# A change to a kernel

A Trainium2 kernel in Tile for eight cores. Each change is traced through the code before it is run; then its result is given, and at the end why.

## The inputs

From the reference program:

~~~python
kernel_name = 'mk_conv_preact_d2_conv_nchw1024_r4_b82f04'
~~~

The reference program's inputs, by name, type and shape, before any split over the cores:

~~~text
x: bfloat16 [16, 256, 16, 16]
L0_conv_cheb: bfloat16 [3, 256, 256]
L0_conv_Theta: bfloat16 [3, 16, 16]
L0_conv_W1: bfloat16 [16]
L0_conv_W2: bfloat16 [16, 16]
L0_conv_W3: bfloat16 [16]
L0_conv_b_s: bfloat16 [1, 256, 256]
L0_conv_V_s: bfloat16 [256, 256]
L0_conv_U1: bfloat16 [256]
L0_conv_U2: bfloat16 [16, 256]
L0_conv_U3: bfloat16 [16]
L0_conv_b_e: bfloat16 [1, 16, 16]
L0_conv_V_e: bfloat16 [16, 16]
L0_conv_tw: bfloat16 [16, 16, 1, 3]
L0_conv_tb: bfloat16 [16]
L0_conv_rw: bfloat16 [16, 16]
L0_conv_rb: bfloat16 [16]
L0_conv_gamma: bfloat16 [16]
L0_conv_beta: bfloat16 [16]
L1_conv_gate_w: bfloat16 [8, 256]
L1_conv_w1: bfloat16 [8, 256, 256]
L1_conv_w2: bfloat16 [8, 256, 256]
L1_conv_w3: bfloat16 [8, 256, 256]
~~~

## The kernel

This version passes the check below.

~~~python
from contextlib import ExitStack
from concourse import bass, mybir
F32 = mybir.dt.float32
F32R = mybir.dt.float32r
I32 = mybir.dt.int32
BF = mybir.dt.bfloat16
FP16 = mybir.dt.float16
ALU = mybir.AluOpType
AF = mybir.ActivationFunctionType
AX = mybir.AxisListType
NB = 2
def input_shard_spec():
    return {"x": (("core_a", "core_b", "hbm"), None, None, None)}
def kernel(tc, ins, outs):
    nc = tc.nc
    out = outs[0][:]
    L0 = lambda n: ins["L0_conv_" + n][:]
    L1 = lambda n: ins["L1_conv_" + n][:]
    V, S, G, T = nc.vector, nc.scalar, nc.gpsimd, nc.tensor
    with ExitStack() as es_:
        cp = es_.enter_context(tc.sbuf_pool(name="const", bufs=1))
        wp = es_.enter_context(tc.sbuf_pool(name="work", bufs=1))
        pp = es_.enter_context(tc.psum_pool(name="ps", bufs=1))
        es_.enter_context(tc.manual_schedule(engines={mybir.EngineType.Pool}))
        ordered = ExitStack()
        ordered.enter_context(tc.manual_schedule(engines={mybir.EngineType.PE, mybir.EngineType.Activation, mybir.EngineType.DVE}))
        def ct(shape, dt=F32, name=None):
            return cp.tile(shape, dt, name=name)
        def ps(shape, dt=F32, name="psa", tag="a"):
            return pp.tile(shape, dt, name=name, tag=tag, bufs=1 if tag[0] == "o" else 2)
        xs = ct([128, 4, 256], BF, "xs")
        xv = ins["x"][:].rearrange("b (c p) f t -> p b c (f t)", p=128)
        unat = ct([17, 256], BF, "unat")
        wsm = ct([16, 130], BF, "wsm")
        nc.sync.dma_start(out=xs[:, 0:2, :], in_=xv[:, 0])
        nc.scalar.dma_start(out=xs[:, 2:4, :], in_=xv[:, 1])
        nc.sync.dma_start(out=unat[0:1, :], in_=L0("U1").unsqueeze(0))
        nc.scalar.dma_start(out=unat[1:17, :], in_=L0("U2"))
        nc.sync.dma_start(out=wsm[:, 80:81], in_=L0("U3").unsqueeze(1))
        nc.scalar.dma_start(out=wsm[:, 64:80], in_=L0("W2"))
        nc.sync.dma_start(out=wsm[:, 81:82], in_=L0("W3").unsqueeze(1))
        nc.scalar.dma_start(out=wsm[:, 0:48].rearrange("f (k o) -> f k o", k=3), in_=L0("Theta").rearrange("k f o -> f k o"))
        nc.sync.dma_start(out=wsm[:, 48:64], in_=L0("rw").rearrange("o f -> f o"))
        nc.sync.dma_start(out=wsm[:, 82:130].rearrange("c (o d) -> c o d", d=3), in_=L0("tw")[:, :, 0, :].rearrange("o c d -> c o d"))
        ve_n = ct([16, 16], BF, "ve_n")
        nc.sync.dma_start(out=ve_n[:], in_=L0("V_e"))
        tbrb = ct([2, 16], BF, "tbrb")
        nc.sync.dma_start(out=tbrb[0:1, :], in_=L0("tb").unsqueeze(0))
        nc.sync.dma_start(out=tbrb[1:2, :], in_=L0("rb").unsqueeze(0))
        be_n = ct([16, 16], BF, "be_n")
        nc.sync.dma_start(out=be_n[:], in_=L0("b_e")[0])
        w1c = ct([16, 1], BF, "w1c")
        nc.sync.dma_start(out=w1c[:], in_=L0("W1").unsqueeze(1))
        bs_n = ct([128, 2, 256], BF, "bs_n")
        nc.sync.dma_start(out=bs_n[:], in_=L0("b_s")[0].rearrange("(c p) m -> p c m", p=128))
        vsT = ct([128, 2, 256], BF, "vsT")
        nc.sync.dma_start_transpose(out=vsT[:], in_=L0("V_s"))
        chb = ct([128, 6, 256], BF, "chb")
        nc.sync.dma_start(out=chb[:], in_=L0("cheb").rearrange("k (c p) n -> p (k c) n", p=128))
        gate_n = ct([8, 256], BF, "gate_n")
        nc.sync.dma_start(out=gate_n[:], in_=L1("gate_w"))
        gb = ct([128, 2, 16], BF, "gb")
        nc.sync.dma_start(out=gb[:, 0, :], in_=L0("gamma").unsqueeze(0).to_broadcast([128, 16]))
        nc.sync.dma_start(out=gb[:, 1, :], in_=L0("beta").unsqueeze(0).to_broadcast([128, 16]))
        w1T = ct([128, 2, 2048], BF, "w1T")
        w3T = ct([128, 2, 2048], BF, "w3T")
        w2T = ct([128, 2, 2048], BF, "w2T")
        for q in range(4):
            for dst, nm in ((w1T, "w1"), (w3T, "w3"), (w2T, "w2")):
                nc.sync.dma_start_transpose(
                    out=dst[:, :, q * 512 : (q + 1) * 512],
                    in_=L1(nm)[2 * q : 2 * q + 2].rearrange("e a b -> (e a) b"),
                )
        idf = ct([128, 128], F32, "idf")
        V.memset(idf[:], 1.0)
        wu = ct([128, 512], BF, "wu")
        V.memset(wu[:], 1.0)
        idb = ct([128, 128], BF, "idb")
        def warm(n, lhsT):
            pw = ps([128, 512], tag="c")
            for i in range(n):
                T.matmul(pw[:], lhsT=lhsT, rhs=wu[:], start=(i == 0), stop=(i == n - 1))
        warm(7, wu[:, 0:128])
        g16 = ct([128, 16, 8], F32, "g16")
        V.memset(g16[:], 1.0 / 16)
        rep = ct([16, 16, 8], BF, "rep")
        V.memset(rep[:], 1.0)
        mh = ct([128, 4], F32, "mh")
        V.memset(mh[:], -0.5)
        ones2 = ct([2, 128], BF, "ones2")
        V.memset(ones2[:], 1.0)
        G.affine_select(out=idf[:], in_=idf[:], pattern=[[-1, 128]], compare_op=ALU.is_equal, fill=0.0, base=0, channel_multiplier=1)
        G.affine_select(out=g16[:], in_=g16[:], pattern=[[-8, 16], [0, 8]], compare_op=ALU.is_ge, fill=0.0, base=0, channel_multiplier=1)
        G.affine_select(out=g16[:], in_=g16[:], pattern=[[8, 16], [0, 8]], compare_op=ALU.is_ge, fill=0.0, base=7, channel_multiplier=-1)
        G.affine_select(out=rep[:], in_=rep[:], pattern=[[-1, 16], [0, 8]], compare_op=ALU.is_equal, fill=0.0, base=0, channel_multiplier=1)
        g16f = g16[:].rearrange("p a b -> p (a b)")
        repf = rep[:].rearrange("a b c -> a (b c)")
        V.tensor_copy(idb[:], idf[:])
        m8 = ct([128, 8], F32, "m8")
        V.tensor_reduce(out=m8[:], in_=idf[:].rearrange("p (f t) -> p t f", t=8), axis=AX.X, op=ALU.add)
        sel = ct([128, 16], F32, "sel")
        V.tensor_reduce(out=sel[:], in_=idf[:].rearrange("p (f t) -> p f t", t=8), axis=AX.X, op=ALU.add)
        mk16 = ct([128, 2, 16], F32, "mk16")
        G.memset(mk16[:], 0.0)
        G.tensor_copy(mk16[:, 0, 0:8], m8[:])
        G.tensor_copy(mk16[:, 1, 8:16], m8[:])
        R = ct([16, 2, 16, 8], F32, "R")
        G.tensor_copy(R[:], idf[0:16, 0:16].rearrange("p (h t) -> p h t", h=2).unsqueeze(2).to_broadcast([16, 2, 16, 8]))
        def gn_coefs(st, n, name, tag="a", hook=None):
            V.tensor_tensor(out=st[:, :, :, 0], in0=st[:, :, :, 1], in1=st[:, :, :, 1], op=ALU.mult)
            pg = ps([128, n, 2, 3], tag=tag)
            T.matmul(pg[:], lhsT=g16f, rhs=st[:], start=True, stop=True)
            if hook is not None:
                hook()
            gm = ct([128, n, 3], F32, name + "gm")
            V.tensor_reduce(out=gm[:], in_=pg[:].rearrange("p n i v -> p n v i"), axis=AX.X, op=ALU.add)
            va = ct([128, n], F32, name + "va")
            V.tensor_tensor(out=va[:], in0=gm[:, :, 1], in1=gm[:, :, 1], op=ALU.mult)
            V.scalar_tensor_tensor(out=va[:], in0=gm[:, :, 2], scalar=1.0 / 128, in1=va[:], op0=ALU.mult, op1=ALU.subtract)
            V.scalar_tensor_tensor(out=va[:], in0=gm[:, :, 0], scalar=1e-5, in1=va[:], op0=ALU.add, op1=ALU.add)
            rs = ct([128, n], F32, name + "rs")
            G.tensor_tensor(out=rs[:], in0=va[:], in1=mh[:, 0:n], op=ALU.pow)
            nb = ct([128, n], F32, name + "nb")
            V.scalar_tensor_tensor(out=nb[:], in0=gm[:, :, 1], scalar=-1.0, in1=rs[:], op0=ALU.mult, op1=ALU.mult)
            return rs, nb
        st1 = ct([128, 4, 2, 3], F32, "st1")
        for q in range(4):
            V.bn_stats(out=st1[:, q].rearrange("p a b -> p (a b)"), in_=xs[:, q, :])
        pt = ps([128, 2, 128], BF, "pt", tag="m")
        for c in range(2):
            T.transpose(pt[:, c, 0:17], unat[:, c * 128 : (c + 1) * 128], idb[0:17, 0:17])
        ug = ct([128, 2, 17], F32, "ug")
        S.copy(ug[:], pt[:, :, 0:17])
        wd = ct([128, 128], BF, "wd")
        def hook():
            V.tensor_scalar(out=wd[:], in0=idf[:], scalar1=st1[:, 0, 0, 0:1], scalar2=None, op0=ALU.mult)
            warm(8, wd[:])
        rs1, nb1 = gn_coefs(st1, 4, "g1", hook=hook)
        xn = ct([128, 4, 2, 16, 8], F32, "xn")
        for q, hs, eng in ((0, slice(0, 2), V), (1, slice(0, 2), S), (2, slice(0, 2), V), (3, slice(0, 1), S), (3, slice(1, 2), V)):
            src = xs[:, q, :].rearrange("p (f h t) -> p h f t", f=16, h=2)[:, hs]
            if eng is V:
                V.tensor_scalar(out=xn[:, q, hs], in0=src, scalar1=rs1[:, q : q + 1], scalar2=nb1[:, q : q + 1], op0=ALU.mult, op1=ALU.add)
            else:
                S.activation(out=xn[:, q, hs], in_=src, func=AF.Identity, scale=rs1[:, q : q + 1], bias=nb1[:, q : q + 1])
        pr = ps([128, 160], tag="m")
        T.matmul(pr[:, 0:130], lhsT=repf, rhs=wsm[:], start=True, stop=True)
        rp = ct([128, 130], F32, "rp")
        V.tensor_copy(rp[:], pr[:, 0:130])
        w2r = rp[:, 64:80]
        w3r = rp[:, 81:82]
        u3I = ct([128, 8], F32, "u3I")
        G.tensor_scalar(out=u3I[:], in0=m8[:], scalar1=rp[:, 80:81], scalar2=None, op0=ALU.mult)
        tB = ct([128, 64, 8], F32R, "tB")
        G.tensor_tensor(out=tB[:], in0=rp[:, 0:64].unsqueeze(2).to_broadcast([128, 64, 8]), in1=m8[:].unsqueeze(1).to_broadcast([128, 64, 8]), op=ALU.mult)
        pt2 = ps([16, 64], BF, "pt2", tag="m")
        T.transpose(pt2[:, 0:16], ve_n[:], idb[0:16, 0:16])
        veT = ct([16, 16], F32, "veT")
        S.activation(out=veT[:], in_=pt2[:, 0:16], func=AF.Copy, scale=0.5)
        dg0 = ct([16, 17], F32, "dg0")
        G.tensor_copy(dg0[:, 0:16], idf[0:16, 0:16])
        G.tensor_copy(dg0[:, 16:17], w1c[:])
        Mc = ct([128, 2, NB, 48], F32, "Mc")
        G.memset(Mc[:], 0.0)
        idw = ct([128, 384], BF, "idw")
        G.memset(idw[:], 0.0)
        G.tensor_copy(idw[:, 128:256], idf[:])
        vsb = ct([128, 2, 256], F32R, "vsb")
        G.tensor_scalar(out=vsb[:], in0=vsT[:], scalar1=0.5, scalar2=None, op0=ALU.mult)
        eband = ct([128, 26], F32, "eband")
        G.memset(eband[:], 0.0)
        G.tensor_copy(eband[:, 9:17], m8[:])
        twB = ct([128, 2, 16, 16], F32R, "twB")
        twt = ct([128, 3, 2, 16, 16], F32, "twt")
        for dt in range(3):
            for h in range(2):
                o0 = 8 - 8 * h + dt
                G.tensor_tensor(
                    out=twt[:, dt, h],
                    in0=rp[:, 82:130].rearrange("p (o d) -> p o d", d=3)[:, :, dt : dt + 1].to_broadcast([128, 16, 16]),
                    in1=eband[:, o0 : o0 + 16].unsqueeze(1).to_broadcast([128, 16, 16]),
                    op=ALU.mult,
                )
        G.tensor_tensor(out=twt[:, 0], in0=twt[:, 0], in1=twt[:, 1], op=ALU.add)
        G.tensor_tensor(out=twB[:], in0=twt[:, 0], in1=twt[:, 2], op=ALU.add)
        idh = ct([128, 128], BF, "idh")
        G.tensor_scalar(out=idh[:], in0=idf[:], scalar1=0.5, scalar2=None, op0=ALU.mult)
        gbf = ct([128, 2, 16], F32, "gbf")
        G.tensor_scalar(out=gbf[:, 0, :], in0=gb[:, 0, :], scalar1=16.0, scalar2=None, op0=ALU.mult)
        G.tensor_copy(gbf[:, 1, :], gb[:, 1, :])
        xb = ct([128, 64, 16], F32, "xb")
        for b in range(NB):
            G.tensor_tensor(
                out=xb[:, 32 * b : 32 * b + 32],
                in0=xs[:, 2 * b : 2 * b + 2].rearrange("p c (o t) -> p (c o) t", t=16),
                in1=gbf[:, 1, :].unsqueeze(1).to_broadcast([128, 32, 16]),
                op=ALU.add,
            )
        X = ct([128, NB, 2, 2, 3, 128], F32R, "X")
        pys = {}
        tbr16 = ct([2, 16, 16], BF, "tbr16")
        V.tensor_copy(tbr16[:], tbrb[:].unsqueeze(2).to_broadcast([2, 16, 16]))
        tBf = tB[:].rearrange("p a b -> p (a b)")
        pxs = {}
        def th_pe(i, dummies=0):
            b, c, h = i // 4, (i // 2) % 2, i % 2
            px = ps([128, 512], tag=f"o{h}")
            for _ in range(dummies):
                T.matmul(px[:], lhsT=idb[:], rhs=wu[:], start=True, stop=True)
            T.matmul(px[:, 0:384], lhsT=xh[:, b, h, c * 128 : (c + 1) * 128], rhs=tBf[:, 0:384], start=True, stop=True)
            pxs[i] = px
        def th_cp(i, eng=None):
            b, c, h = i // 4, (i // 2) % 2, i % 2
            dst = X[:, b, c, h].rearrange("p a b -> p (a b)")
            if eng is V:
                V.tensor_copy(dst, pxs[i][:, 0:384])
            else:
                S.copy(dst, pxs[i][:, 0:384])
        def res_pe(b):
            for c in range(2):
                pys[b, c] = ps([128, 256], tag=f"o{c}")
                T.matmul(pys[b, c][:], lhsT=ones2[:], rhs=tbr16[:].rearrange("p a b -> p (a b)"), start=True, stop=False)
                for h in range(2):
                    T.matmul(
                        pys[b, c][:].rearrange("p (o t) -> p o t", t=16)[:, :, 8 * h : 8 * h + 8],
                        lhsT=xh[:, b, h, c * 128 : (c + 1) * 128], rhs=tB[:, 48:64, :], start=False, stop=False,
                    )
        xnf = xn[:].rearrange("p q h f t -> p q h (f t)")
        pP = ps([128, NB, 2, 17])
        for b in range(NB):
            for h in range(2):
                for c in range(2):
                    T.matmul(pP[:, b, h], lhsT=xnf[:, 2 * b + c, h], rhs=ug[:, c, 0:17], start=(c == 0), stop=(c == 1))
        xT = ct([128, NB, 2, 256], F32, "xT")
        xh = ct([128, NB, 2, 256], F32R, "xh")
        pTs = []
        def transposes(b):
            pT = ps([128, 2, 256], tag="c")
            for h in range(2):
                for c in range(2):
                    T.transpose(pT[:, h, c * 128 : (c + 1) * 128], xnf[:, b * 2 + c, h], idf[:])
            pTs.append(pT)
        transposes(0)
        Ps = ct([128, NB * 2, 17], F32, "Ps")
        S.copy(Ps[:], pP[:].rearrange("p b h j -> p (b h) j"))
        D = ct([128, 2, NB, 16], F32, "D")
        V.tensor_tensor(
            out=D[:],
            in0=mk16[:].unsqueeze(2).to_broadcast([128, 2, NB, 16]),
            in1=pP[:].rearrange("p b h j -> p h b j")[:, :, :, 0:1].to_broadcast([128, 2, NB, 16]),
            op=ALU.mult,
        )
        pG = ps([16, 2, NB, 16], tag="m")
        for h in range(2):
            T.matmul(pG[:, 1], lhsT=sel[:], rhs=D[:, h], start=(h == 0), stop=(h == 1))
        for b in range(NB):
            for h in range(2):
                T.matmul(pG[:, 0, b, h * 8 : h * 8 + 8], lhsT=Ps[:, 2 * b + h, 1:17], rhs=u3I[:], start=True, stop=True)
        transposes(1)
        S.copy(xh[:, 0], pTs[0][:])
        GL = ct([16, 2, NB, 16], F32, "GL")
        V.tensor_copy(GL[:], pG[:])
        V.tensor_copy(xT[:, 0], pTs[0][:])
        S.copy(xh[:, 1], pTs[1][:])
        pc = ps([16, NB, 16])
        for b in range(NB):
            T.matmul(pc[:, b], lhsT=be_n[:], rhs=idb[0:16, 0:16], start=True, stop=False)
            T.matmul(pc[:, b], lhsT=GL[:, 0, b], rhs=GL[:, 1, b], start=False, stop=True)
        pw = ps([128, 512], tag="o1")
        for i in range(2):
            T.matmul(pw[:], lhsT=idb[:], rhs=wu[:], start=(i == 0), stop=(i == 1))
        te = ct([16, NB, 16], F32, "te")
        S.activation(out=te[:], in_=pc[:], func=AF.Tanh, scale=0.5)
        pd = ps([16, NB, 16], tag="m")
        T.matmul(pd[:], lhsT=veT[:], rhs=te[:], start=True, stop=True)
        th_pe(0, 2)
        mx = ct([16, NB], F32, "mx")
        V.tensor_reduce(out=mx[:], in_=pd[:], axis=AX.X, op=ALU.max, negate=True)
        th_pe(1)
        ee = ct([16, NB, 16], F32, "ee")
        zz = ct([16, NB], F32, "zz")
        for b in range(NB):
            S.activation(out=ee[:, b], in_=pd[:, b], func=AF.Exp, bias=mx[:, b : b + 1], accum_out=zz[:, b : b + 1])
        rz = ct([16, NB], F32, "rz")
        V.reciprocal(rz[:], zz[:])
        dg = ct([16, NB, 17], F32, "dg")
        V.tensor_tensor(out=dg[:], in0=dg0[:].unsqueeze(1).to_broadcast([16, NB, 17]), in1=rz[:].unsqueeze(2).to_broadcast([16, NB, 17]), op=ALU.mult)
        V.tensor_copy(xT[:, 1], pTs[1][:])
        th_cp(0)
        p2 = ps([16, NB, 17])
        for b in range(NB):
            T.matmul(p2[:, b], lhsT=ee[:, b], rhs=dg[:, b], start=True, stop=True)
        EZ = ct([16, NB, 17], F32, "EZ")
        V.tensor_copy(EZ[:], p2[:])
        pe = ps([128, 2, NB, 17], tag="m")
        for h in range(2):
            T.matmul(pe[:, h], lhsT=R[:, h].rearrange("p f t -> p (f t)"), rhs=EZ[:], start=True, stop=True)
        th_pe(2, 1)
        V.tensor_tensor(
            out=Mc[:, :, :, 0:16].rearrange("p h b j -> p (h b) j"),
            in0=w2r.unsqueeze(1).to_broadcast([128, 4, 16]),
            in1=pe[:].rearrange("p h b j -> p (h b) j")[:, :, 16:17].to_broadcast([128, 4, 16]),
            op=ALU.mult,
        )
        S.activation(out=Mc[:, :, :, 32:48].rearrange("p h b j -> p (h b) j"), in_=pe[:].rearrange("p h b j -> p (h b) j")[:, :, 0:16], func=AF.Copy, scale=w3r)
        th_cp(1, V)
        lr = ct([16, NB, 2, 256], F32, "lr")
        th = ct([128, NB, 2, 256], F32R, "th")
        es = ct([128, NB, 2, 256], F32R, "es")
        dgz = ct([128, NB, 2, 128], F32R, "dgz")
        sm_ = ct([128, NB, 2], F32, "smx")
        sz = ct([128, NB, 2], F32, "sz")
        rZ = ct([128, NB, 2], F32, "rZ")
        A = ct([128, NB, 3, 2, 256], F32R, "A")
        sg = ct([128, NB, 2, 256], F32R, "sg")
        yr = ct([128, NB, 32, 16], F32, "yr")
        ysq = ct([128, NB, 32, 16], F32, "ysq")
        x1 = ct([128, 4, 256], F32, "x1")
        xg = ct([128, 2, NB, 256], F32, "xg")
        xgb = ct([128, 2, NB, 256], BF, "xgb")
        cbb = ct([128, NB, 2, 8], BF, "cbb")
        tg = ("a", "c")
        pfs, pSs, pEs, pos = {}, {}, {}, {}
        def pf_pe(b):
            pfs[b] = ps([48, 256], tag=tg[b])
            for h in range(2):
                T.matmul(pfs[b][:], lhsT=Mc[:, h, b], rhs=xT[:, b, h], start=(h == 0), stop=(h == 1))
        def pf_cp(b):
            S.copy(lr[:, b, 0], pfs[b][0:16, :])
            V.tensor_copy(lr[:, b, 1], pfs[b][32:48, :])
        def pq(b, c):
            pq_ = ps([128, 256], tag=tg[b])
            for n in range(2):
                T.matmul(pq_[:], lhsT=bs_n[:, n, c * 128 : (c + 1) * 128], rhs=idw[:, 128 - 128 * n : 384 - 128 * n], start=(n == 0), stop=False)
            T.matmul(pq_[:], lhsT=lr[:, b, 1, c * 128 : (c + 1) * 128], rhs=lr[:, b, 0], start=False, stop=True)
            S.activation(out=th[:, b, c], in_=pq_[:], func=AF.Tanh, scale=0.5)
        def S_pe(b, j):
            for kt in range(2):
                if j == 0:
                    pSs[b, kt] = ps([128, 256], tag=tg[b])
                T.matmul(pSs[b, kt][:], lhsT=vsb[:, j, kt * 128 : (kt + 1) * 128], rhs=th[:, b, j], start=(j == 0), stop=(j == 1))
        def S_max(b, kt):
            V.tensor_reduce(out=sm_[:, b, kt : kt + 1], in_=pSs[b, kt][:], axis=AX.X, op=ALU.max, negate=True)
        def S_exp(b, kt):
            S.activation(out=es[:, b, kt], in_=pSs[b, kt][:], func=AF.Exp, bias=sm_[:, b, kt : kt + 1], accum_out=sz[:, b, kt : kt + 1])
        def S_diag(b, kt):
            V.reciprocal(rZ[:, b, kt : kt + 1], sz[:, b, kt : kt + 1])
            V.tensor_scalar(out=dgz[:, b, kt], in0=idf[:], scalar1=rZ[:, b, kt : kt + 1], scalar2=None, op0=ALU.mult)
        def E_pe(b, kt):
            if kt == 0:
                pEs[b] = ps([128, 2, 256], tag="m")
            for mt in range(2):
                T.matmul(pEs[b][:, mt, kt * 128 : (kt + 1) * 128], lhsT=es[:, b, kt, mt * 128 : (mt + 1) * 128], rhs=dgz[:, b, kt], start=True, stop=True)
        def A_(b, k):
            V.tensor_tensor(out=A[:, b, k], in0=pEs[b][:], in1=chb[:, 2 * k : 2 * k + 2], op=ALU.mult)
        def conv(b, k, h):
            if k == 0:
                pos[b, h] = ps([128, 256], tag=tg[b])
            for mt in range(2):
                T.matmul(pos[b, h][:], lhsT=X[:, b, mt, h, k], rhs=A[:, b, k, mt], start=(k == 0 and mt == 0), stop=(k == 2 and mt == 1))
        def sg_(b, h):
            S.activation(out=sg[:, b, h], in_=pos[b, h][:], func=AF.Relu)
        def tw_pe(b, h):
            for c in range(2):
                T.matmul(pys[b, c][:], lhsT=sg[:, b, h, c * 128 : (c + 1) * 128], rhs=twB[:, h].rearrange("p a b -> p (a b)"), start=False, stop=(h == 1))
        def tail(b):
            s_ = ct([128, 32], F32, f"s{b}")
            m_ = ct([128, 32], F32, f"m{b}")
            ss = ct([128, 32], F32, f"ss{b}")
            hs = (slice(0, 16), slice(16, 32))
            S.activation(out=yr[:, b, hs[0]], in_=pys[b, 0][:].rearrange("p (o t) -> p o t", t=16), func=AF.Relu)
            V.tensor_scalar(out=yr[:, b, hs[1]], in0=pys[b, 1][:].rearrange("p (o t) -> p o t", t=16), scalar1=0.0, scalar2=None, op0=ALU.max)
            yield
            for c in range(2):
                S.activation(out=ysq[:, b, hs[c]], in_=yr[:, b, hs[c]], func=AF.Square)
                V.tensor_reduce(out=s_[:, hs[c]], in_=yr[:, b, hs[c]], axis=AX.X, op=ALU.add)
                yield
            G.tensor_scalar(out=m_[:], in0=s_[:], scalar1=1.0 / 16, scalar2=None, op0=ALU.mult)
            G.tensor_tensor(out=yr[:, b], in0=yr[:, b], in1=m_[:].unsqueeze(2).to_broadcast([128, 32, 16]), op=ALU.subtract)
            if b == 0:
                wd2 = ct([128, 128], BF, "wd2")
                G.tensor_scalar(out=wd2[:], in0=idf[:], scalar1=m_[:, 0:1], scalar2=None, op0=ALU.mult)
                pw2 = ps([128, 512], tag="m")
                for i in range(6):
                    T.matmul(pw2[:], lhsT=wd2[:], rhs=wu[:], start=(i == 0), stop=(i == 5))
            G.tensor_tensor(out=yr[:, b], in0=yr[:, b], in1=gbf[:, 0, :].unsqueeze(1).to_broadcast([128, 32, 16]), op=ALU.mult)
            va = ct([128, 32], F32, f"va{b}")
            V.tensor_tensor(out=va[:], in0=s_[:], in1=s_[:], op=ALU.mult)
            for c in range(2):
                V.tensor_reduce(out=ss[:, hs[c]], in_=ysq[:, b, hs[c]], axis=AX.X, op=ALU.add)
                yield
            V.scalar_tensor_tensor(out=va[:], in0=ss[:], scalar=16.0, in1=va[:], op0=ALU.mult, op1=ALU.subtract)
            yield
            V.tensor_scalar(out=va[:], in0=va[:], scalar1=0.0, scalar2=256e-5, op0=ALU.max, op1=ALU.add)
            yield
            r_ = ct([128, 32], F32, f"r{b}")
            t_ = ct([128, 32], F32, f"t{b}")
            V.tensor_scalar(out=r_[:].bitcast(I32), in0=va[:].bitcast(I32), scalar1=-0.5, scalar2=1597463007.0, op0=ALU.mult, op1=ALU.add)
            yield
            for it in range(2):
                V.scalar_tensor_tensor(out=t_[:], in0=r_[:], scalar=-0.5, in1=r_[:], op0=ALU.mult, op1=ALU.mult)
                yield
                V.tensor_tensor(out=t_[:], in0=t_[:], in1=va[:], op=ALU.mult)
                yield
                V.scalar_tensor_tensor(out=r_[:], in0=t_[:], scalar=1.5, in1=r_[:], op0=ALU.add, op1=ALU.mult)
                yield
            st2 = ct([128, 2, 2, 3], F32, f"st2{b}")
            x1q = [x1[:, 2 * b + c].rearrange("p (o t) -> p o t", t=16) for c in range(2)]
            for c in range(2):
                V.tensor_tensor(out=yr[:, b, hs[c]], in0=yr[:, b, hs[c]], in1=r_[:, hs[c]].unsqueeze(2).to_broadcast([128, 16, 16]), op=ALU.mult)
                yield
            for c in range(2):
                V.tensor_tensor(out=x1q[c], in0=yr[:, b, hs[c]], in1=xb[:, 32 * b + 16 * c : 32 * b + 16 * c + 16], op=ALU.add)
                yield
            for c in range(2):
                V.bn_stats(out=st2[:, c].rearrange("p a b -> p (a b)"), in_=x1[:, 2 * b + c])
                yield
            V.tensor_tensor(out=st2[:, :, :, 0], in0=st2[:, :, :, 1], in1=st2[:, :, :, 1], op=ALU.mult)
            yield
            pg = ps([128, 2, 2, 3], tag=tg[b])
            T.matmul(pg[:], lhsT=g16f, rhs=st2[:], start=True, stop=True)
            yield
            gm = ct([128, 2, 3], F32, f"gm{b}")
            V.tensor_reduce(out=gm[:], in_=pg[:].rearrange("p n i v -> p n v i"), axis=AX.X, op=ALU.add)
            yield
            vb = ct([128, 2], F32, f"vb{b}")
            V.tensor_tensor(out=vb[:], in0=gm[:, :, 1], in1=gm[:, :, 1], op=ALU.mult)
            yield
            V.scalar_tensor_tensor(out=vb[:], in0=gm[:, :, 2], scalar=1.0 / 128, in1=vb[:], op0=ALU.mult, op1=ALU.subtract)
            yield
            V.scalar_tensor_tensor(out=vb[:], in0=gm[:, :, 0], scalar=1e-5, in1=vb[:], op0=ALU.add, op1=ALU.add)
            yield
            rs = ct([128, 2], F32, f"rs{b}")
            G.tensor_tensor(out=rs[:], in0=vb[:], in1=mh[:, 0:2], op=ALU.pow)
            yield
            nb = ct([128, 2], F32, f"nb{b}")
            V.scalar_tensor_tensor(out=nb[:], in0=gm[:, :, 1], scalar=-1.0, in1=rs[:], op0=ALU.mult, op1=ALU.mult)
            S.activation(out=xgb[:, 0, b], in_=x1[:, 2 * b], func=AF.Identity, scale=rs[:, 0:1], bias=nb[:, 0:1])
            V.tensor_scalar(out=xgb[:, 1, b], in0=x1[:, 2 * b + 1], scalar1=rs[:, 1:2], scalar2=nb[:, 1:2], op0=ALU.mult, op1=ALU.add)
            yield
            for c in range(2):
                S.activation(out=xg[:, c, b], in_=x1[:, 2 * b + c], func=AF.Identity, scale=rs[:, c : c + 1], bias=nb[:, c : c + 1])
                yield
            pl = ps([128, 2, 8], tag=tg[b])
            for q in range(2):
                for c in range(2):
                    T.matmul(pl[:, q], lhsT=xg[:, c, b, q * 128 : (q + 1) * 128], rhs=gtT[:, c], start=(c == 0), stop=(c == 1))
            yield
            lg = ct([128, 2, 8], F32, f"lg{b}")
            V.tensor_copy(lg[:], pl[:])
            yield
            m8v = ct([128, 2, 8], F32, f"m8v{b}")
            for q in range(2):
                V.max(out=m8v[:, q], in_=lg[:, q])
            yield
            dlt = ct([128, 2], F32, f"dlt{b}")
            V.tensor_sub(dlt[:], m8v[:, :, 0], m8v[:, :, 1])
            S.activation(out=dlt[:], in_=dlt[:], func=AF.Tanh, scale=0.5)
            ge = ct([128, 2, 8], F32, f"ge{b}")
            V.tensor_tensor(out=ge[:], in0=lg[:], in1=m8v[:, :, 1:2].to_broadcast([128, 2, 8]), op=ALU.is_ge)
            e1 = ct([128, 2, 8], F32, f"e1{b}")
            V.tensor_tensor(out=e1[:], in0=lg[:], in1=m8v[:, :, 0:1].to_broadcast([128, 2, 8]), op=ALU.is_equal)
            yield
            V.scalar_tensor_tensor(out=e1[:], in0=e1[:], scalar=2.0, in1=ge[:], op0=ALU.mult, op1=ALU.subtract)
            yield
            V.tensor_tensor(out=e1[:], in0=e1[:], in1=dlt[:].unsqueeze(2).to_broadcast([128, 2, 8]), op=ALU.mult)
            yield
            V.tensor_tensor(out=cbb[:, b], in0=e1[:], in1=ge[:], op=ALU.add)
            yield
        cbB = ct([128, NB, 8, 256], BF, "cbB")
        ob = ct([128, NB, 512], BF, "ob")
        every = [ct([128, 8, 512], BF, "every0")]
        def moe(b, lag, defer=False):
            acc = [ps([128, 256], tag=f"o{c}") for c in range(2)]
            h0s, hhs = {}, {}
            def up(e):
                p1 = ps([128, 2, 256], tag="m")
                p3 = ps([128, 2, 256], tag="a")
                for pp_, ww in ((p1, w1T), (p3, w3T)):
                    for f in range(2):
                        for c in range(2):
                            T.matmul(pp_[:, f], lhsT=ww[:, c, e * 256 + f * 128 : e * 256 + f * 128 + 128], rhs=xgb[:, c, b], start=(c == 0), stop=(c == 1))
                gl = wp.tile([128, 2, 256], BF, name="gl", tag="gl", bufs=3)
                S.activation(out=gl[:], in_=p1[:], func=AF.Gelu)
                h0s[e] = wp.tile([128, 2, 256], BF, name="h0", tag="h0", bufs=5)
                V.tensor_tensor(out=h0s[e][:], in0=p3[:], in1=gl[:], op=ALU.mult)
            def combine(e):
                if e % 2 == 0:
                    pcb = ps([128, 2, 256], tag="m")
                    for j in range(2):
                        for q in range(2):
                            T.matmul(pcb[:, j, q * 128 : (q + 1) * 128], lhsT=cbb[:, b, q, e + j : e + j + 1].to_broadcast([128, 128]), rhs=idh[:], start=True, stop=True)
                    S.copy(cbB[:, b, e : e + 2], pcb[:])
                hhs[e] = wp.tile([128, 2, 256], BF, name="hh", tag=f"hh{b}", bufs=8 if defer else 3)
                V.tensor_tensor(out=hhs[e][:], in0=h0s[e][:], in1=cbB[:, b, e].unsqueeze(1).to_broadcast([128, 2, 256]), op=ALU.mult)
            def down(e, cs=(0,) if defer else (0, 1)):
                for c in cs:
                    for f in range(2):
                        T.matmul(acc[c][:], lhsT=w2T[:, f, e * 256 + c * 128 : e * 256 + c * 128 + 128], rhs=hhs[e][:, f], start=(e == 0 and f == 0), stop=(e == 7 and f == 1))
            for e in range(8):
                up(e)
                yield
                if e >= lag:
                    combine(e - lag)
                if e >= lag + 1:
                    down(e - lag - 1)
            for e in range(8 - lag, 8):
                combine(e)
                down(e - 1)
                yield
            down(7)
            for c in range(2):
                if defer and c:
                    for e in range(8):
                        down(e, cs=(1,))
                V.tensor_tensor(out=ob[:, b, c * 256 : c * 256 + 256], in0=acc[c][:], in1=x1[:, 2 * b + c], op=ALU.add)
                yield
        def take(gen, n):
            for _ in range(n):
                if next(gen, gen) is gen:
                    return False
            return True
        pf_pe(0)
        pf_cp(0)
        th_pe(3)
        pq(0, 0)
        pq(0, 1)
        th_cp(2)
        th_cp(3, V)
        S_pe(0, 0)
        S_pe(0, 1)
        pf_pe(1)
        th_pe(4)
        S_max(0, 0)
        S_max(0, 1)
        S_exp(0, 0)
        S_exp(0, 1)
        S_diag(0, 0)
        S_diag(0, 1)
        pf_cp(1)
        E_pe(0, 0)
        E_pe(0, 1)
        pq(1, 0)
        pq(1, 1)
        th_cp(4)
        th_pe(5)
        th_pe(6)
        A_(0, 0)
        th_cp(5)
        A_(0, 1)
        A_(0, 2)
        th_cp(6)
        th_pe(7)
        S_pe(1, 0)
        S_pe(1, 1)
        th_cp(7)
        for k in range(3):
            for h in range(2):
                conv(0, k, h)
            if k == 0:
                res_pe(0)
        S_max(1, 0)
        S_max(1, 1)
        S_exp(1, 0)
        S_exp(1, 1)
        sg_(0, 0)
        sg_(0, 1)
        tw_pe(0, 0)
        tw_pe(0, 1)
        S_diag(1, 0)
        S_diag(1, 1)
        t0 = tail(0)
        take(t0, 1)
        E_pe(1, 0)
        E_pe(1, 1)
        take(t0, 4)
        pre = ct([128, 1], F32, "pre")
        S.activation(out=pre[:], in_=es[:, 1, 1, 0:1], func=AF.Gelu)
        gtT = ct([128, 2, 8], F32, "gtT")
        pt3 = ps([128, 2, 16], BF, "pt3", tag="a")
        for c in range(2):
            T.transpose(pt3[:, c, 0:8], gate_n[:, c * 128 : (c + 1) * 128], idb[0:8, 0:8])
        S.copy(gtT[:], pt3[:, :, 0:8])
        take(t0, 9)
        A_(1, 0)
        for h in range(2):
            conv(1, 0, h)
        take(t0, 6)
        res_pe(1)
        A_(1, 1)
        for h in range(2):
            conv(1, 1, h)
        take(t0, 6)
        A_(1, 2)
        for h in range(2):
            conv(1, 2, h)
        take(t0, 2)
        sg_(1, 0)
        sg_(1, 1)
        tw_pe(1, 0)
        tw_pe(1, 1)
        ordered.close()
        take(t0, 100)
        with tc.high_priority():
            take(tail(1), 100)
        take(moe(0, 3), 100)
        ov = out.rearrange("(r b) (c p) h w -> b c p r (h w)", b=2, p=128)
        ev1 = [ct([128, 8, 256], BF, f"ev1{c}") for c in range(2)]
        with tc.collective(replica_groups=[list(range(8))], shared_outs=[every[0][:], ev1[0][:], ev1[1][:]], sems=3) as cc:
            cc.remote_dma_broadcast_einops(every[0][:], ob[:, 0], remote_sem=cc.sems[0], repeat="R p f -> S p R f")
            m1 = moe(1, 3, defer=True)
            take(m1, 12)
            cc.remote_dma_broadcast_einops(ev1[0][:], ob[:, 1, 0:256], remote_sem=cc.sems[1], repeat="R p f -> S p R f")
            take(m1, 100)
            cc.remote_dma_broadcast_einops(ev1[1][:], ob[:, 1, 256:512], remote_sem=cc.sems[2], repeat="R p f -> S p R f")
            cc.wait_inc(cc.sems[0], 16, acquire=[every[0][:]])
            for c in range(2):
                nc.sync.dma_start(out=ov[0, c], in_=every[0][:, :, c * 256 : (c + 1) * 256])
            for c in range(2):
                cc.wait_inc(cc.sems[1 + c], 16, acquire=[ev1[c][:]])
                nc.sync.dma_start(out=ov[1, c], in_=ev1[c][:])
~~~

## The check

Each version is built for the chip and then run in the instruction-level simulator with its race detector on. The run must end, and the outputs must be finite and agree with the reference within bounds. A version can fail by a data race, a semaphore race, a deadlock, NaN or inf, wrong values, a read of memory that it has not written, or a refusal by the build. The simulator fills memory that was never written with NaN and refuses most reads of bytes that still belong to an earlier tile. Tile gives a tile its slot at its first write; tiles of one tag take their slots in the order in which the code first writes them, while other ready work may be reordered; a deadlock over slots is found when the kernel is built.

## Change 1, to the kernel above

~~~diff
--- before.py
+++ after.py
@@ -276,7 +276,7 @@
         th_pe(0, 2)
         mx = ct([16, NB], F32, "mx")
         V.tensor_reduce(out=mx[:], in_=pd[:], axis=AX.X, op=ALU.max, negate=True)
-        th_pe(1)
+        th_pe(1, 1)
         ee = ct([16, NB, 16], F32, "ee")
         zz = ct([16, NB], F32, "zz")
         for b in range(NB):
@@ -295,7 +295,7 @@
         pe = ps([128, 2, NB, 17], tag="m")
         for h in range(2):
             T.matmul(pe[:, h], lhsT=R[:, h].rearrange("p f t -> p (f t)"), rhs=EZ[:], start=True, stop=True)
-        th_pe(2, 1)
+        th_pe(2, 2)
         V.tensor_tensor(
             out=Mc[:, :, :, 0:16].rearrange("p h b j -> p (h b) j"),
             in0=w2r.unsqueeze(1).to_broadcast([128, 4, 16]),
@@ -522,15 +522,15 @@
             return True
         pf_pe(0)
         pf_cp(0)
-        th_pe(3)
+        th_pe(3, 1)
         pq(0, 0)
         pq(0, 1)
         th_cp(2)
         th_cp(3, V)
         S_pe(0, 0)
         S_pe(0, 1)
+        th_pe(4)
         pf_pe(1)
-        th_pe(4)
         S_max(0, 0)
         S_max(0, 1)
         S_exp(0, 0)
@@ -538,42 +538,39 @@
         S_diag(0, 0)
         S_diag(0, 1)
         pf_cp(1)
+        th_pe(5)
         E_pe(0, 0)
         E_pe(0, 1)
-        pq(1, 0)
-        pq(1, 1)
         th_cp(4)
-        th_pe(5)
-        th_pe(6)
+        th_cp(5)
+        res_pe(0)
         A_(0, 0)
-        th_cp(5)
         A_(0, 1)
         A_(0, 2)
-        th_cp(6)
-        th_pe(7)
-        S_pe(1, 0)
-        S_pe(1, 1)
-        th_cp(7)
+        pq(1, 0)
         for k in range(3):
             for h in range(2):
                 conv(0, k, h)
-            if k == 0:
-                res_pe(0)
+        sg_(0, 0)
+        sg_(0, 1)
+        pq(1, 1)
+        tw_pe(0, 0)
+        tw_pe(0, 1)
+        S_pe(1, 0)
+        S_pe(1, 1)
+        t0 = tail(0)
+        take(t0, 1)
         S_max(1, 0)
+        take(t0, 1)
+        th_pe(6)
+        th_pe(7)
+        take(t0, 1)
         S_max(1, 1)
         S_exp(1, 0)
         S_exp(1, 1)
-        sg_(0, 0)
-        sg_(0, 1)
-        tw_pe(0, 0)
-        tw_pe(0, 1)
-        S_diag(1, 0)
-        S_diag(1, 1)
-        t0 = tail(0)
-        take(t0, 1)
-        E_pe(1, 0)
-        E_pe(1, 1)
-        take(t0, 4)
+        take(t0, 2)
+        th_cp(6)
+        th_cp(7)
         pre = ct([128, 1], F32, "pre")
         S.activation(out=pre[:], in_=es[:, 1, 1, 0:1], func=AF.Gelu)
         gtT = ct([128, 2, 8], F32, "gtT")
@@ -581,20 +578,27 @@
         for c in range(2):
             T.transpose(pt3[:, c, 0:8], gate_n[:, c * 128 : (c + 1) * 128], idb[0:8, 0:8])
         S.copy(gtT[:], pt3[:, :, 0:8])
-        take(t0, 9)
+        take(t0, 3)
+        S_diag(1, 0)
+        take(t0, 3)
+        S_diag(1, 1)
+        take(t0, 3)
+        E_pe(1, 0)
+        E_pe(1, 1)
+        res_pe(1)
+        take(t0, 8)
         A_(1, 0)
         for h in range(2):
             conv(1, 0, h)
-        take(t0, 6)
-        res_pe(1)
+        take(t0, 4)
         A_(1, 1)
         for h in range(2):
             conv(1, 1, h)
-        take(t0, 6)
+        take(t0, 2)
         A_(1, 2)
         for h in range(2):
             conv(1, 2, h)
-        take(t0, 2)
+        take(t0, 1)
         sg_(1, 0)
         sg_(1, 1)
         tw_pe(1, 0)
~~~

### Trace

1. The diff, hunk by hunk.
 - `th_pe(1, 1)`: one dummy matmul into the o1 tile.
 - `th_pe(2, 2)`: a second dummy into o0.
 - `th_pe(3, 1)`: one dummy into o1.
 - `th_pe(4)` moves ahead of `pf_pe(1)` (o0 against c).
 - `th_pe(5)` moves ahead of `E_pe(0, ...)`. `th_cp(5)` and `res_pe(0)` move ahead of `A_(0, ...)` (o0, o1). `pq(1, 0)` moves behind the `A_(0, k)` calls, and `pq(1, 1)` behind `sg_(0, ...)` (c).
 - `sg_`, `tw_pe` and `tail(0)` for b=0 move ahead of the softmax of b=1. `th_pe(6)`, `th_pe(7)`, `th_cp(6)` and `th_cp(7)` go between takes of t0 (o0, o1, X).
 - `S_diag(1, ...)`, `E_pe(1, ...)` and `res_pe(1)` move behind the gtT block; the take counts change.

2. Banks. `ps` gives o0 and o1 one buffer each and a, c and m two each: 2 + 6 = 8 tiles of one bank. No tag or size changes, so space is unaffected. PE, ACT and DVE run in code order until `ordered.close()`, and Pool throughout. A slot cycle would therefore need a tile whose first write comes in code before the last reader of the tile it replaces.

3. Tag o0, one slot. The order is px0, px2, px4, pys[0,0], px6, pys[1,0], then acc of moe(0).
 - px0: `th_cp(0)` stands before `th_pe(2, 2)`.
 - px2: `th_cp(2)` stands before `S_pe(0, 0)`, hence before the moved `th_pe(4)`.
 - px4: `th_cp(4)` stands before `res_pe(0)`.
 - pys[0,0]: its last reader is the Relu ahead of the first yield of `tail`, traced by `take(t0, 1)`. `th_pe(6)` comes after two takes.
 - px6: `th_cp(6)` comes before `res_pe(1)`.
 Every reader precedes the next writer in code.

4. Tag o1, one slot. The order is the warm tile pw, px1, px3, px5, pys[0,1], px7, pys[1,1].
 - `th_cp(1, V)` is before `pf_pe(0)` and so before `th_pe(3, 1)`.
 - `th_cp(3, V)` is before `th_pe(5)`, and `th_cp(5)` is directly before `res_pe(0)`.
 - pys[0,1] is read by the max-with-0.0 `V.tensor_scalar` in the same first take, before `th_pe(7)`.
 - `th_cp(7)` is before `res_pe(1)`.
 The order holds here too.

5. Could another group clear the open pys group? `res_pe(0)` opens it with `start=True` on the ones2 matmul, and `tw_pe(0, 1)` ends it with `stop=(h == 1)`. The Trainium skill's PSUM page says a first matmul clears the written-bits of its whole 2 KiB bank in the quadrants it touches. Between the two calls PE runs conv(0) in tag a and pq(1,0), pq(1,1) in tag c. pw2 (tag m) and `th_pe(6)` follow `tw_pe(0, 1)`. For b=1, between `res_pe(1)` and `tw_pe(1, ...)` there are conv(1) in c and the pg of tail(0) in a. No other tile shares a pys bank in either window.

6. Dummies. `T.matmul(px[:], lhsT=idb[:], rhs=wu[:], start=True, stop=True)` is [128,128] by [128,512], bf16 into 2 KiB of fp32: exactly one bank. wu comes from a memset and idb from `V.tensor_copy(idb[:], idf[:])`, both much earlier. The real matmul then restarts columns 0:384 with `start=True`, and the copies read only 0:384. The values of ones that remain in 384:512 are not read.

7. Tag a, two slots: pP, pc, p2, pfs[0], pq(0,0), pq(0,1), two pSs[0], two pos[0], pt3, then pg and pl of tail(0). `S_exp(0, 1)` precedes `conv(0, 0, 0)`; both `sg_(0, ...)` precede pt3; pt3 is read at once by `S.copy(gtT[:], ...)`. pg appears at yield 22 and is read at 23, with no other a tile between them. Nothing waits on a later line.

8. Tag c: pTs[0], pTs[1], pfs[1], pq(1,0), pq(1,1), pSs[1,0], pSs[1,1], pos[1,0], pos[1,1]. pTs[1] is read by `V.tensor_copy(xT[:, 1], ...)` and the xh copy. `pf_cp(1)` precedes `pq(1, 0)`. Each tanh sits inside its own `pq`. pSs[1] is read last by `S_exp(1, 1)`, ahead of `conv(1, 0, 0)`. The two slots turn over in order.

9. Tag m: pd, pe, pEs[0], pw2, pEs[1], then moe. `A_(0, 2)` reads pEs[0] last, before tail(0) starts. pw2 is traced in the fourth resumption of t0 and has no reader. `E_pe(1, 0)` comes later, and `A_(1, 2)` precedes moe. Two slots suffice.

10. Yields of tail(0): 1 after yr; 2–3 row sums; 4–5 square sums; 6, 7, 8; 9–14 two Newton rounds; 15–16; 17–18; 19–20; 21; 22 pg; 23 gm; 24–26; 27 rs; 28 xgb; 29–30 xg; 31 pl. The new takes are 1+1+1+2 = 5, then 3+3+3 = 14, +8 = 22, +4 = 26, +2 = 28, +1 = 29. pl reads gtT only at step 31, in `take(t0, 100)`; gtT is bound and written after step 5. No name is used early.

11. Does any moved read precede its write?
 - `pq(1, 0)` reads lr[1], written by `pf_cp(1)` earlier.
 - `S_pe(1, 0)` and `S_pe(1, 1)` read th[1] after both pq calls.
 - `pre` reads es[:,1,1], written by `S_exp(1, 1)` one take earlier.
 - `E_pe(1, 0)` reads dgz[1], after both `S_diag(1, ...)`, which read sz from the exps.
 - `A_(1, 0)` follows both `E_pe(1, ...)`.
 - conv(0) reads X[:,0], from `th_cp(0)` to `th_cp(3, V)`, all done earlier. conv(1) reads X[:,1] from copies 4 to 7; the last two now stand just before the `pre` line, well ahead of `conv(1, 0, 0)`.
 - `tw_pe(0, ...)` follows both `sg_(0, ...)`.
 Every read has its writer earlier in code.

12. Cross-engine cycle over wd2? PE issues pw2 after wd2 on Pool, which needs s_ from DVE and yr from ACT and DVE. In the third `take(t0, 1)`, DVE does only the second row sum and ACT only the second Square, which need yr. S_max(1,1), S_exp(1,0) and S_exp(1,1) then precede `take(t0, 2)` and need `S_pe(1, 1)`, which is ahead of pw2 on PE. All edges point backwards in code, so four in-order queues cannot block each other.

13. Arithmetic. pys still adds bias, residual h=0 and 1, then tw h=0 and 1. conv still runs k 0 to 2 with the same start and stop flags. No operand of a contributing operation changes, so the values should stay.

14. Weighing. The riskiest change is `th_pe(6)` and `th_pe(7)` in the single o0 and o1 slots between pys[0] and pys[1]. It is closed on one side by `take(t0, 1)`, which reads both pys tiles, and on the other by `th_cp(6)` and `th_cp(7)` before `res_pe(1)`. Dependencies and slots all point backwards, and no fault was found. The forecast is that the version passes.

Verdict before the run: it passes the check (chance of passing: 94 in 100).

### Result

The version passed the check.

## Why change 1 passed

A near version deadlocked:

~~~text
concourse.bass_interp.DeadlockException: Deadlock detected!
Tile psa_430 (needed by I-431, InstMatmult from kernel.py::222) is waiting for a slot of tag 'o1' of pool 'ps' (bufs=1); all of that tag's slots are held by psa_419.
If the tiles on a line above must be live at the same time, raise bufs= for their tag or give some of them another tag.
Core 0, ins I-432, InstMatmult from kernel.py::224 deadlocked waiting for instruction I-431, InstMatmult from kernel.py::222 to start in instruction I-432
Core 0, ins I-433, InstMatmult from kernel.py::224 deadlocked waiting for instruction I-432, InstMatmult from kernel.py::224 to start in instruction I-433
[cut]
~~~

From that version to this one:

~~~diff
--- before.py
+++ after.py
@@ -542,11 +542,11 @@
         E_pe(0, 0)
         E_pe(0, 1)
+        th_cp(4)
+        th_cp(5)
         res_pe(0)
-        th_cp(4)
         A_(0, 0)
         A_(0, 1)
         A_(0, 2)
         pq(1, 0)
-        th_cp(5)
         for k in range(3):
             for h in range(2):
~~~

The change was easiest to break where `res_pe(0)` now takes the single slots of o0 and o1 right after `E_pe(0, 1)` in PE's order. The o1 slot is held by the px of `th_pe(5)` until `th_cp(5)` has read it. Here `th_cp(4)` and `th_cp(5)` both stand ahead of `res_pe(0)`, so the scalar engine needs only matmuls already issued.

The near version left `th_cp(5)` behind `pq(1, 0)`. Its message names a tile of tag o1 needed by I-431, with I-432 and I-433 waiting behind it. That matches `res_pe` for c=1: the `ones2` matmul, then two residual matmuls. psa_419, the holder, is the px of `th_pe(5)`, the tile of tag o1 that the code writes last before this one. The ring: I-431 waits for `th_cp(5)`; that copy sits on the scalar engine behind the tanh in `pq(1, 0)`; the tanh needs matmuls queued on PE behind I-431.

`th_cp(4)` also stood behind `res_pe(0)` there, yet nothing ahead of it on the scalar engine needed PE work after `res_pe(0)`, so o0 could drain. The deciding rule, from the code's `manual_schedule` and `bufs=1` and the message: a queue held in code order must not wait for a slot whose last reader depends on later work of that queue.

On a chip. No chip run of this version is shown, and a pass in the simulator leaves that open.

The trace in hindsight. The forecast was right. Step 4 decided it: "`th_cp(5)` is directly before `res_pe(0)`" is exactly what the near version lacked. Step 2's condition, a first write placed before the old tile's last reader, is necessary; the near version's o0 suggests it is not sufficient by itself, and the step claimed only necessity. Recounted and correct: the 31 yields up to pl, the takes 5, 14, 22, 26, 28 and 29, pw2 in the fourth resumption, and 8 PSUM banks. Step 14 ranked `th_pe(6)` and `th_pe(7)` as riskiest, while the run shows a failure at `res_pe(0)`; step 4 had closed that place. Step 1 is wrong about `res_pe(1)`: it already stood behind the gtT block, and the change moves it forward, ahead of `A_(1, 0)`; steps 3 to 5 use its true place, so the forecast did not rest on the slip. The pass settles the slot-order and gtT doubts for the simulator.

To carry over. When a matmul group moves earlier into a one-slot PSUM tag under manual engine order, find the old tile's last reader and check that nothing ahead of it on its own engine needs matmuls queued behind the moved group.
